# A change to a kernel

A Trainium2 kernel in raw Bass. Each change is traced through the code before it is run; then its result is given, and at the end why.

## The inputs

The reference program's inputs, by name, type and shape:

~~~text
x: float32 [16, 256, 256]
ctx_1024: float32 [16, 256, 256]
g_xattn: float32 [1]
g_ffn: float32 [1]
L0_xattn_w_q: float32 [256, 256]
L0_xattn_b_q: float32 [256]
L0_xattn_w_k: float32 [256, 256]
L0_xattn_b_k: float32 [256]
L0_xattn_w_v: float32 [256, 256]
L0_xattn_b_v: float32 [256]
L0_xattn_w_o: float32 [256, 256]
L0_xattn_b_o: float32 [256]
L0_ffn_conf_w: float32 [8, 256]
L0_ffn_conf_b: float32 [8]
L0_ffn_gate_w: float32 [8, 1024, 256]
L0_ffn_up_w: float32 [8, 1024, 256]
L0_ffn_down_w: float32 [8, 256, 1024]
L0_ffn_wealth: float32 [8]
~~~

## The kernel

This version passes the check below. Parts that the changes do not touch are left out, as marked.

~~~python
import concourse.bass as bass
from concourse import mybir
from contextlib import ExitStack
BATCHES, SEQ, D = 16, 256, 256
HEADS, DK = 16, 16
EXPERTS, INNER = 8, 1024
P = 128
TOKENS = BATCHES * SEQ
HC = D // P
QT = SEQ // P
SLOT = 32
GROUPS = HEADS * SLOT // P
# ... lines 13 to 17 left out
TILE = 256
TT = TILE // P
FIRST = P
REGION = TOKENS + TILE
STAGES = 3
EARLY = 2
# ... lines 24 to 32 left out
WCOLS = 3 * HC * INNER
# ... lines 34 to 41 left out
def build_program(nc, x, ctxT, wq, wk, wv, wo, bq, bk, bv, bo, confT, conf_b, wealth, g_attn, g_ffn,
                  gate_T, up_T, down_T, ident, tri, expert_row, expert_no, token_no, ones_at, pick_rows, pad_rows, out):
    disp = nc.dram_tensor("dispatched", [EXPERTS * REGION, ROW], fp32, kind="Internal").ap()
    with ExitStack() as keep:
        def sb(stack, name, shape, dt=fp32):
            return stack.enter_context(nc.sbuf_tensor(name, shape, dt))
        def sem(name):
            return keep.enter_context(nc.semaphore(name))
        stage = [sb(keep, f"stage{i}", [P, WCOLS]) for i in range(EARLY)]
# ... lines 51 to 57 left out
        s_stage = [[sem(f"stage{b}_loaded{n}") for n in range(3)] for b in range(STAGES)]
        s_split = [sem(f"weights_split{n}") for n in range(3)]
        s_hi = sem("weights_hi")
        s_padded = [sem("low_experts_padded"), sem("high_experts_padded")]
        third = WCOLS // 3
        def load_third(eng, e, n, to):
            of = (gate_T, up_T, down_T)[n][e % EXPERTS]
            eng.dma_start(to[:, n * third:(n + 1) * third], of).then_inc(s_stage[e % STAGES][n], 16)
        *attention, handed = attention_stage(nc, sb, sem, load_third, stage, disp, out, x, ctxT, wq, wk, wv, wo,
                        bq, bk, bv, bo, confT, conf_b, wealth, g_attn, g_ffn, ident, tri,
                        expert_row, expert_no, token_no, ones_at, pick_rows, pad_rows, idn, pads, s_padded, counts, tiles)
        *experts, load_ahead = expert_stage(nc, sb, sem, load_third, disp, out, idn, tiles, stage, s_stage, s_hi, s_split, s_padded,
# ... lines 70 to 86 left out
class Alone:
    def __init__(self, eng, name, seen):
        self.eng, self.seen, self.register = eng, seen, eng.alloc_register(name)
    def wait_ge(self, semaphore, value):
        if not isinstance(value, int):
            self.eng.reg_mov(self.register, value)
            value = self.register
        self.eng.wait_ge(*self.seen)
        self.eng.wait_ge(semaphore, value)
def attention_stage(nc, sb_in, sem, load_third, stage, disp, out, x, ctxT, wq, wk, wv, wo,
                    bq, bk, bv, bo, confT, conf_b, wealth, g_attn, g_ffn, ident, tri,
                    expert_row, expert_no, token_no, ones_at, pick_rows, pad_rows, idn, pads, s_padded, counts, tiles):
    with ExitStack() as own:
# ... lines 100 to 108 left out
        x_all = sb("x_all", [P, BATCHES, QT, D])
# ... lines 110 to 129 left out
        tok = sb("tok", [P, BATCHES * QT], i32)
        tri_s = sb("tri_s", [P, P])
        before = sb("before", [P, P], f32r)
# ... lines 133 to 187 left out
        s = {n: sem(n) for n in names}
        misc_read = [sem(f"misc_read{n}") for n in range(MISC)]
# ... lines 190 to 192 left out
        class Use:
# ... lines 194 to 203 left out
            def free(self, eng, what):
                n, uses = self.place(what)
                if not (isinstance(uses, int) and uses == 0):
# ... lines 207 to 214 left out
        def units_before(b):
            last = isinstance(b, int) and b == BATCHES - 1
            return b * len(UNITS) + (2 * len(STACKS) if not last else len(STACKS))
        def unit(b, what):
            order = [n for n in UNITS if n not in STACKS] if isinstance(b, int) and b >= BATCHES - 2 else UNITS
            return units_before(b) + order.index(what)
        def is_last(b):
            return isinstance(b, int) and b == BATCHES - 1
# ... lines 223 to 243 left out
        ITER14 = Use(without(AHEAD), after_all(full_use(BATCHES - 3)))
# ... lines 245 to 247 left out
        def over_batches(eng, body):
            body(0, 0, ITER0, True, True, False, False)
            body(1, 1, ITER1, True, True, True, False)
            with eng.Fori(1, BATCHES // 2 - 1) as i:
                for b, par in ((i * 2, 0), (i * 2 + 1, 1)):
                    body(b, par, full_use(b), True, True, True, True)
            body(BATCHES - 2, 0, ITER14, False, True, True, True)
            body(BATCHES - 1, 1, ITER15, False, False, True, True)
        def of_batch(b, t):
            return x_all[:, bass.ds(b, 1), t, :].rearrange("p o d -> p (o d)")
        def is_first(b):
            return isinstance(b, int) and b == 0
# ... lines 260 to 268 left out
        def attention_over(eng):
            eng.wait_ge(s["counted"], 1)
            eng.wait_ge(s["second_ready"], BATCHES)
            eng.wait_ge(s["scattered"], BATCHES * 16 * 2 * QT)
            eng.wait_ge(s["x2_stored"], 16 * BATCHES)
# ... lines 274 to 280 left out
        def sync_attention(sp):
# ... lines 282 to 315 left out
            for b in range(2, BATCHES):
# ... lines 317 to 320 left out
            for e in range(EARLY):
                sp.dma_start(disp[e * REGION:e * REGION + FIRST], pads[:]).then_inc(s["first_rows_padded"], 16)
# ... lines 323 to 326 left out
            def body(b, par, use, ahead, nxt, back, late):
                if isinstance(b, int) and ahead:
# ... lines 329 to 336 left out
                if is_last(b):
                    sp.wait_ge(s["x2_stored"], 16 * (BATCHES - 2))
# ... lines 339 to 344 left out
            return (lambda: store_residual(BATCHES - 1, EPILOGUE), lambda: pad_experts(sp, range(EXPERTS // 2)))
        def tensor_attention(pe):
# ... lines 347 to 392 left out
            def write_unit(n):
                if not (isinstance(n, int) and n == 0):
# ... lines 395 to 422 left out
            def score(b, par, pair):
                if pair == 0:
                    pe.wait_ge(s["shifted"], b * (16 * HPP) + 16 * HPP)
                if has_two_homes(b) and pair > 0:
                    if pair == 1:
                        pe.wait_ge(s["max_taken"], BATCHES * HPAIRS)
# ... lines 429 to 509 left out
            def body(b, par, use, ahead, nxt, back, late):
# ... lines 511 to 516 left out
                if isinstance(b, int) and b < 2:
# ... lines 518 to 529 left out
                if isinstance(b, int) and ahead:
# ... lines 531 to 572 left out
            last_batch = BATCHES - 1
# ... lines 574 to 579 left out
            def count_rows():
                pe.wait_ge(s["rows_ready"], BATCHES)
# ... lines 582 to 588 left out
        def scalar_attention(act):
# ... lines 590 to 607 left out
            def norm_x2(b, par):
                act.wait_ge(s["ln2_scaled"], b + 1)
                if not (isinstance(b, int) and b < 2):
# ... lines 611 to 614 left out
            def read_whole(to, what, use):
                use.written(act, what)
                nc.scalar.activation(to, use.bank(what)[:], ACT.Copy).then_inc(use.freed(what), 1)
# ... lines 618 to 628 left out
            def read_pv(b, g):
                act.wait_ge(s["pv_done"], b * GROUPS + (g + 1))
                nc.scalar.activation(oS[:, g, :], pv[:, 0:SEQ], ACT.Copy).then_inc(s["pv_read"], 1)
# ... lines 632 to 637 left out
            def high_part(b, what, use):
# ... lines 639 to 641 left out
                nc.scalar.activation(high[what][:], dense[what][:], ACT.Copy).then_inc(s["high_chain"], 1)
            act.wait_ge(s["first_loaded"], 16 * NFIRST)
            nc.scalar.activation(bqs[:], bq_s[:], ACT.Copy, scale=DK ** -0.5).then_inc(s["consts_made"], 1)
# ... lines 645 to 694 left out
            def out_of_last():
                read_whole(oT[:], "TN", EPILOGUE)
                second_weight(BATCHES - 2)
            over_batches(act, body)
            return (out_of_last, lambda: norm_x2(BATCHES - 1, (BATCHES - 1) % 2), lambda: read_whole(x2T[:], "TX2", EPILOGUE),
                    lambda: sigmoid(EPILOGUE), lambda: second_weight(BATCHES - 1))
        def vector_attention(dve):
# ... lines 702 to 706 left out
            def stats_x(b):
                if isinstance(b, int) and b < 2:
                    dve.wait_ge(s["x_loaded"], b * 16 + 16)
                else:
                    dve.wait_ge(s["x_rest_loaded"], 16 * (BATCHES - 2))
# ... lines 712 to 746 left out
                V.tensor_tensor(w_rest[what][:], raw[:], w_high[what][:].bitcast(fp32), ALU.subtract).then_inc(s["w_split"], 1)
# ... lines 748 to 811 left out
            def space_early_experts(use):
                use.written(dve, "KNOWN")
                known = use.bank("KNOWN")[0:1, 0, 0:EARLY]
                V.tensor_scalar(extra[:], known, -1.0, float(FIRST), ALU.mult, ALU.add).then_inc(s["extra_known"], 1)
# ... lines 816 to 875 left out
                    residual(b - 1, use)
                max_of_next(4)
                if late:
                    positions(b - 2, par, use)
                max_of_next(5)
                max_of_next(6)
                max_of_next(7)
                if nxt:
                    read_maxima(b + 1, use)
                if back:
                    read_logits(b - 1, use)
            b = BATCHES - 1
            def out_of_last():
                norm_heads(b, 0, EPILOGUE)
                norm_heads(b, 1, EPILOGUE)
                first_choice(b - 1)
                second_choice(b - 1)
                residual(b, EPILOGUE)
                positions(b - 1, 1 - b % 2, EPILOGUE)
            def route_last():
                read_logits(b, EPILOGUE)
                first_choice(b)
                second_choice(b)
                positions(b, b % 2, EPILOGUE2)
            def count():
                EPILOGUE2.written(dve, "COUNT")
                link = chain(dve, "count_chain", 2, 0)
                link(V.tensor_copy(counts[:], EPILOGUE2.bank("COUNT")[:, 0, 0:EXPERTS]))
                link(V.tensor_scalar(tiles[:], EPILOGUE2.bank("COUNT")[:, 0, 0:EXPERTS], float(TILE - 1 - FIRST), None, ALU.add))
                V.tensor_single_scalar(tiles[:], tiles[:], TILE.bit_length() - 1, ALU.arith_shift_right).then_inc(s["counted"], 1)
            over_batches(dve, body)
            return out_of_last, route_last, count
        def gpsimd_attention(pool, load_ahead):
            G = nc.gpsimd
            alone = Alone(pool, "pool_awaited", (s["half_made"], 1))
            def scale_of(b, name, stats_ready, mv_, rstd_, shift_, done):
                alone.wait_ge(s[stats_ready], b + 1)
                link = chain(alone, name, 3, b)
                link(G.tensor_scalar(rstd_[:], mv_[:, :, 1], EPS, None, ALU.add))
                link(G.tensor_tensor(rstd_[:], rstd_[:], minus_half[:], ALU.pow))
                link(G.tensor_tensor(shift_[:], mv_[:, :, 0], rstd_[:], ALU.mult))
                G.tensor_scalar(shift_[:], shift_[:], -1.0, None, ALU.mult).then_inc(s[done], 1)
            def scale_x(b):
                scale_of(b, "scale_chain", "ln_stats", mv, rstd, shift, "ln_scaled")
            def add_bias(b):
                pool.wait_ge(s["ln_done"], b * QT + QT)
                xb = x_all[:, bass.ds(b, 1)].rearrange("p o t d -> p (o t) d")
                G.tensor_tensor(xb, xb, bo_s[:].unsqueeze(1).to_broadcast([P, QT, D]), ALU.add).then_inc(s["bias_added"], 1)
            def split_ctx(c, par, use):
                alone.wait_ge(s["ctx_loaded"], c * 16 + 16)
                use.written(alone, "V")
                G.tensor_copy(c_high[par][:], cT[par][:]).then_inc(s["ctx_high_made"], 1)
                alone.wait_ge(s["ctx_high_made"], c - 2)
                G.tensor_tensor(c_rest[par][:], cT[par][:], c_high[par][:].bitcast(fp32), ALU.subtract).then_inc(s["ctx_split"], 1)
            def split(b, what, use, units):
                use.read(alone, what)
                if not is_first(b):
                    alone.wait_ge(s["unit_written"], units)
                G.tensor_copy(high[what][:], dense[what][:]).then_inc(s["high_chain"], 1)
                alone.wait_ge(s["high_chain"], b * 2 + (1 if what == "K" else 2))
                G.tensor_tensor(rest[what][:], dense[what][:], high[what][:].bitcast(fp32),
                                ALU.subtract).then_inc(s["q_split" if what == "Q" else "k_split"], 1)
            def scatter(b, par):
                alone.wait_ge(s["rows_ready"], b + 1)
                for t in range(QT):
                    for c in range(2):
                        pool.indirect_dma_start(disp, bass.IndirectOffsetOnAxis(posi[:, c, t:t + 1], axis=0),
                                                row[par][:, t, :], None).then_inc(s["scattered"], 16)
            G.memset(minus_half[:], -0.5).then_inc(s["half_made"], 1)
            pool.wait_ge(s["half_made"], 1)
            scale_x(0)
            scale_x(1)
            pool.wait_ge(s["consts_loaded"], 16 * NCONST)
            pool.wait_ge(s["consts_made"], 2)
            G.tensor_scalar(bo_s[:], bo_s[:], tg[:, 0:1], None, ALU.mult).then_inc(s["values_made"], 1)
            pool.wait_ge(s["values_made"], 1)
            add_bias(0)
            add_bias(1)
            pool.wait_ge(s["first_rows_padded"], 16 * EARLY)
            def body(b, par, use, ahead, nxt, back, late):
# ... lines 956 to 963 stand in the diff
                if ahead:
                    scale_x(b + 2)
                    split(b + 2, "K", use, units_before(b) + (UNITS.index("K1") + 1 - len(UNITS)))
                if isinstance(b, int) and b == 1:
                    split_ctx(3, 1, use)
                if ahead and not is_first(b):
# ... lines 970 to 978 stand in the diff
                    scatter(b - 2, par)
                if ahead:
                    add_bias(b + 2)
            def scatter_next_to_last():
                scatter(BATCHES - 2, BATCHES % 2)
            def scatter_last():
                scatter(BATCHES - 1, (BATCHES - 1) % 2)
                pad_experts(pool, range(EXPERTS // 2, EXPERTS))
            over_batches(pool, body)
            scale_of(BATCHES - 1, "scale2_chain", "ln2_stats", mv2, rstd2, shift2, "ln2_scaled")
            return scatter_next_to_last, scatter_last
        handed = dict(over=attention_over, s=s, units=units_before(BATCHES - 1) + sum(n not in STACKS for n in UNITS))
        return sync_attention, tensor_attention, scalar_attention, vector_attention, gpsimd_attention, handed
def expert_stage(nc, sb_in, sem, load_third, disp, out, idn, tiles, stage, s_stage, s_hi, s_split, s_padded,
                 early_weight, early_token, note, handed):
    with ExitStack() as own:
        def sb(name, shape, dt=fp32):
            return sb_in(own, name, shape, dt)
        xg = sb("xg", [P, TT, ROW])
        x_early = sb("x_early", [P, HC, EARLY * FIRST])
        silu = [sb(f"silu{i}", [P, 2, TILE]) for i in range(2)]
        h = [sb(f"h{i}", [P, 2, TILE]) for i in range(2)]
        hT = [sb(f"hT{i}", [P, IC // 2, FIRST]) for i in range(2)]
        y = sb("y", [P, TT, D])
        sb("gap0", [P, 176])
        stages = stage + [sb(f"stage{i}", [P, WCOLS]) for i in range(EARLY, STAGES)]
        sb("gap1", [P, 32])
        x_full = sb("x_full", [P, HC, FIRST])
        x_hi = sb("x_hi", [P, HC, TILE], f32r)
        x_lo = sb("x_lo", [P, HC, TILE], f32r)
        y_rest = sb("y_rest", [P, TT, D])
        h_hi = sb("h_hi", [P, IC, TILE], f32r)
        sb("gap2", [P, 224])
        split = sb("w_split", [P, 2, WCOLS], f32r)
        hi, lo = split[:, 0, :], split[:, 1, :]
        sb("gap3", [P, 32])
        h_lo = sb("h_lo", [P, IC, TILE], f32r)
        weight = sb("weight", [P, TT])
        token = sb("token", [P, TT], i32)
        noted_weight = sb("noted_weight", [P, TT])
        noted_token = sb("noted_token", [P, TT], i32)
        gate = [own.enter_context(nc.psum_tensor(f"gate{i}", [P, 2, TILE], fp32)) for i in range(2)]
        up = [own.enter_context(nc.psum_tensor(f"up{i}", [P, 2, TILE], fp32)) for i in range(2)]
        turned = own.enter_context(nc.psum_tensor("turned", [P, HC, TILE], fp32))
        down = [own.enter_context(nc.psum_tensor(f"down{i}", [P, 512], fp32)) for i in range(TT)]
        flip = own.enter_context(nc.psum_tensor("flip", [P, IC // 2, FIRST], fp32))
# ... lines 1025 to 1030 stand in the diff
        s_moved = sem("weights_and_tokens_moved")
        s_pair = sem("gate_up_written")
        s_silu = sem("silu_done")
        s_made = sem("gate_up_empty")
        s_hhi = sem("h_hi_ready")
        s_hlo = sem("h_lo_ready")
        s_flip = sem("h_turned")
        s_flipped = sem("h_turned_read")
        s_down = sem("down_written")
        s_y_rest = sem("down_rest_read")
        s_y = sem("down_read")
        s_added = sem("added")
        s_first_added = sem("first_added")
        s_own_hi = [sem(f"expert{e}_weights_hi") for e in range(EARLY)]
        s_own_split = [[sem(f"expert{e}_weights_split{n}") for n in range(3)] for e in range(EARLY)]
        third = WCOLS // 3
        HALVES = [(0, 0), (1, 0), (0, 1), (1, 1), (2, 0), (2, 1)]
        def part(n, half):
            start = n * third + half * (third // 2)
            return slice(start, start + third // 2)
        def weights(of, mat):
            return of[:, mat * third:(mat + 1) * third].rearrange("p (c n) -> p c n", c=IC if mat == 2 else HC)
        def wait_stage(eng, e, n):
            eng.wait_ge(s_stage[e % STAGES][n], 16 * (e // STAGES + 1))
        ORDER = [*range(EARLY, EXPERTS), *range(EARLY)]
        def splits_before(e):
            return e - EARLY
        def firsts_by(e):
            return e + 1 if e >= EARLY else EXPERTS
        def over_tiles(eng, name, first, rest, before_rest=None):
            r = eng.alloc_register(name)
            eng.reg_mov(r, 0)
            for e in ORDER:
                if e >= EARLY:
                    before = eng.snap(r)
                    first(e, before, before + e)
                count = eng.value_load(tiles[0:1, e:e + 1], min_val=0, max_val=TOKENS // TILE)
                with eng.If(count > 0):
                    if before_rest:
                        before_rest(e, eng.snap(r))
                    with eng.Fori(0, count) as j:
                        done = eng.snap(r)
                        rest(e, j, done, done + firsts_by(e))
                        eng.reg_add(r, r, 1)
            return eng.snap(r)
        def over_tiles_hinted(eng, name, first, rest, before_rest):
            r = eng.alloc_register(name)
            has_rest = eng.alloc_register(name + "_has_rest")
            eng.reg_mov(r, 0)
            for e in ORDER:
                count = eng.value_load(tiles[0:1, e:e + 1], min_val=0, max_val=TOKENS // TILE)
                eng.reg_alu(has_rest, count, 1, op=ALU.min)
                to_branch = eng.mark_branch_hint_location(hint=has_rest)
                if e >= EARLY:
                    before = eng.snap(r)
                    first(e, before, before + e)
                body, end = f"{name}_rest_{e}", f"{name}_end_{e}"
                eng.br_lt(count, 1, on_true=end, on_false=body).branch_hint(to_branch)
                with nc.body(body, valid_engines=[eng.engine]):
                    before_rest(e, eng.snap(r))
                    with eng.Fori(0, count) as j:
                        done = eng.snap(r)
                        rest(e, j, done, done + firsts_by(e))
                        eng.reg_add(r, r, 1)
                nc.switch_bb(end)
            return eng.snap(r)
        def early_bank(of, e, half):
            return of[(e + half) % 2]
        def load_slot(pool, e):
            for n in range(3):
                load_third(pool, e, n, stages[e % STAGES])
        def sync_experts(sp, store_last, pad_low):
            def load_rows(first_row):
                sp.dma_start(xg[:], disp[bass.ds(first_row, TILE)].rearrange("(t p) d -> p t d", p=P)).then_inc(s_rows, 16)
            def first(e, r, n):
                sp.wait_ge(s_noted, n)
                if e == EXPERTS // 2:
                    sp.wait_ge(s_padded[1], 16 * (EXPERTS // 2))
                load_rows(e * REGION)
            def rest(e, j, r, n):
                sp.wait_ge(s_noted, n)
                load_rows(j * TILE + (e * REGION + FIRST))
            for e in range(EARLY):
                sp.dma_start(xg[:, e], disp[e * REGION:e * REGION + FIRST]).then_inc(s_rows, 16)
            store_last()
            pad_low()
            sp.wait_ge(s["pads_stored"], 16)
            attention_over(sp)
            sp.wait_ge(s_padded[0], 16 * (EXPERTS // 2))
            done = over_tiles(sp, "sp_count", first, rest)
            sp.wait_ge(s_noted, done + EXPERTS)
            load_rows(0)
        def tensor_experts(pe, turn_last_heads, turn_last_normed, project_last_out, turn_last_x2, last_logits,
                           last_ranks, count_rows):
            mm = nc.tensor.matmul
            def turn_rows(after_load, tiles_turned=1):
                pe.wait_ge(s_rows, after_load)
                for t in range(TT):
                    for c in range(HC):
                        last = nc.tensor.transpose(turned[:, c, t * P:(t + 1) * P], xg[:, t, c * P:(c + 1) * P], idn[:])
                last.then_inc(s_turned, tiles_turned)
            def gate_up(pair, n):
                pe.wait_ge(s_made, n * PAIRS + (pair + 1))
                for mat, bank in ((0, gate[pair % 2]), (1, up[pair % 2])):
                    for i in range(2):
                        cols = slice((2 * pair + i) * P, (2 * pair + i + 1) * P)
                        terms = [(w, r, c) for w, r in ((hi, x_hi), (hi, x_lo), (lo, x_hi)) for c in range(HC)]
                        for m, (w, r, c) in enumerate(terms):
                            last = mm(bank[:, i, :], weights(w, mat)[:, c, cols], r[:, c, :],
                                      start=m == 0, stop=m == len(terms) - 1)
                last.then_inc(s_pair, 1)
            def contract(pair, r_before, n):
                pe.wait_ge(s_hlo, r_before * PAIRS + (pair + 1))
                if pair == 0:
                    pe.wait_ge(s_y, n * TT)
                for i in (2 * pair, 2 * pair + 1):
                    for t in range(TT):
                        rows, cols = slice(t * P, (t + 1) * P), slice(2 * third + i * D, 2 * third + (i + 1) * D)
                        mm(down[t][:].rearrange("p (n d) -> p n d", n=2), h_hi[:, i, rows], split[:, :, cols],
                           start=i == 0, stop=False, skip_group_check=True)
                        last = mm(down[t][:, 0:D], h_lo[:, i, rows], hi[:, cols],
                                  start=False, stop=i == IC - 1, skip_group_check=True)
                if pair == PAIRS - 1:
                    last.then_inc(s_down, 1)
            def rest(e, j, r, n):
                pe.wait_ge(s_xlo, n + (1 - EARLY))
                gate_up(0, n)
                gate_up(1, n)
                gate_up(2, n)
                contract(0, r, n)
                gate_up(3, n)
                contract(1, r, n)
                turn_rows(n * 16 + 32)
                contract(2, r, n)
                contract(3, r, n)
            def before_rest(e, r):
                for n in range(3):
                    if e < EARLY:
                        pe.wait_ge(s_own_split[e][n], 2)
                    else:
                        pe.wait_ge(s_split[n], 2 * (splits_before(e) + 1))
            def first_gate_up(e, half, n):
                pe.wait_ge(s_made, n * PAIRS + (half + 1))
                w = stages[e % STAGES]
                for mat, bank in ((0, gate[half]), (1, up[half])):
                    if half == 0:
                        wait_stage(pe, e, mat)
                    for c in range(HC):
                        last = mm(bank[:].rearrange("p a b -> p (a b)"), x_full[:, c, :],
                                  weights(w, mat)[:, c, half * (INNER // 2):(half + 1) * (INNER // 2)],
                                  start=c == 0, stop=c == HC - 1)
                last.then_inc(s_pair, 2)
            def flip_h(e, half, n):
                pe.wait_ge(s_made, n * PAIRS + (2 * half + 4))
                pe.wait_ge(s_flipped, 2 * e + half)
                for i in range(IC // 2):
                    last = nc.tensor.transpose(flip[:, i, :], h[half][:].rearrange("p a b -> p (a b)")[:, i * P:(i + 1) * P], idn[:])
                last.then_inc(s_flip, 1)
            def first_contract(e, half, pieces):
                pe.wait_ge(s_flipped, 2 * e + half + 1)
                w = weights(stages[e % STAGES], 2)
                for i in pieces:
                    at = half * (IC // 2) + i
# ... lines 1194 to 1203 stand in the diff
                first_contract(e, 0, (0, 1))
                flip_h(e, 1, n)
                first_contract(e, 0, (2, 3))
                first_contract(e, 1, range(IC // 2)).then_inc(s_down, 1)
            def early_product(e, half, mat):
                if mat == 0 and half == 0:
                    pe.wait_ge(s_xhi, EARLY)
                    for n in range(2):
                        wait_stage(pe, e, n)
                for c in range(HC):
                    last = mm(early_bank((gate, up)[mat], e, half)[:].rearrange("p a b -> p (a b)"),
                              x_early[:, c, e * FIRST:(e + 1) * FIRST],
                              weights(stages[e], mat)[:, c, half * (INNER // 2):(half + 1) * (INNER // 2)],
                              start=c == 0, stop=c == HC - 1)
                if mat == 1:
                    last.then_inc(s_pair, 2)
            def early_flip(e, half):
                pe.wait_ge(s_made, e * PAIRS + (2 * half + 4))
                if half == 1:
                    pe.wait_ge(s_flipped, 2 * e + 1)
                for i in range(IC // 2):
                    last = nc.tensor.transpose(early_bank(gate, e, 0)[:].rearrange("p a b -> p (a b)")[:, i * P:(i + 1) * P],
                                               h[half][:].rearrange("p a b -> p (a b)")[:, i * P:(i + 1) * P], idn[:])
                last.then_inc(s_flip, 1)
            def early_contract(e, half, pieces):
                wait_stage(pe, e, 2)
                pe.wait_ge(s_flipped, 2 * e + half + 1)
                w = weights(stages[e], 2)
                for i in pieces:
                    at = half * (IC // 2) + i
                    last = mm(early_bank(up, e, 0)[:].rearrange("p a b -> p (a b)")[:, 0:D], hT[half][:, i, :], w[:, at, :],
                              start=at == 0, stop=at == IC - 1)
                return last
            turn_last_heads()
            pe.wait_ge(s["unit_read"], handed["units"])
            turn_rows(16 * EARLY, EARLY)
            turn_last_normed()
            early_product(0, 0, 0)
            project_last_out()
            early_product(0, 0, 1)
            early_product(0, 1, 0)
            early_product(0, 1, 1)
            turn_last_x2()
            early_flip(0, 0)
            last_logits()
            early_contract(0, 0, (0, 1))
            early_flip(0, 1)
            early_contract(0, 0, (2, 3))
            early_contract(0, 1, range(IC // 2)).then_inc(s_down, 1)
            last_ranks()
            early_product(1, 0, 0)
            count_rows()
            early_product(1, 0, 1)
            pe.wait_ge(s_y, TT)
            early_product(1, 1, 0)
            early_product(1, 1, 1)
            early_flip(1, 0)
            early_contract(1, 0, (0, 1))
            early_flip(1, 1)
            early_contract(1, 0, (2, 3))
            early_contract(1, 1, range(IC // 2)).then_inc(s_down, 1)
            pe.wait_ge(s_y, EARLY * TT)
            pe.wait_ge(s_flipped, 2 * EARLY)
            turn_rows(16 * EARLY + 16)
            over_tiles_hinted(pe, "pe_count", first, rest, before_rest)
# ... lines 1269 to 1275 stand in the diff
                    act.wait_ge(s_pair, n * PAIRS + (pair + 1))
                    nc.scalar.activation(silu[pair % 2][:], gate[pair % 2][:], ACT.Silu).then_inc(s_silu, 1)
                    act.wait_ge(s_made, n * PAIRS + (pair + 3))
                    nc.scalar.activation(h_hi[:, 2 * pair:2 * pair + 2, :], h[pair % 2][:], ACT.Copy).then_inc(s_hhi, 1)
                high_of_rows(n + 2)
            def round_part(e, m, half, done):
                wait_stage(act, e, m)
                nc.scalar.activation(hi[:, part(m, half)], stages[e % STAGES][:, part(m, half)], ACT.Copy).then_inc(done, 1)
            def before_rest(e, r):
                if e < EARLY:
                    act.wait_ge(s_down, r + EXPERTS)
                    for m in range(3):
                        act.wait_ge(s_split[m], 2 * splits_before(EXPERTS))
                    for m, half in HALVES:
                        round_part(e + EXPERTS, m, half, s_own_hi[e])
            def first(e, r, n):
                def round_weights(*halves):
                    for m, half in halves:
                        round_part(e, m, half, s_hi)
                def first_silu(half):
                    act.wait_ge(s_pair, n * PAIRS + (2 * half + 2))
                    nc.scalar.activation(silu[half][:], gate[half][:], ACT.Silu).then_inc(s_silu, 2)
                def read_flip(half):
                    act.wait_ge(s_flip, 2 * e + half + 1)
                    nc.scalar.activation(hT[half][:], flip[:], ACT.Copy).then_inc(s_flipped, 1)
                round_weights(*HALVES[:3])
                first_silu(0)
                act.wait_ge(s_down, n)
                round_weights(*HALVES[3:5])
                first_silu(1)
                read_flip(0)
                round_weights(*HALVES[5:])
                read_flip(1)
                high_of_rows(n + 2)
            def early_silu(e, half):
                act.wait_ge(s_pair, e * PAIRS + (2 * half + 2))
                nc.scalar.activation(silu[half][:], early_bank(gate, e, half)[:], ACT.Silu).then_inc(s_silu, 2)
            def read_early_flip(e, half):
                act.wait_ge(s_flip, 2 * e + half + 1)
                nc.scalar.activation(hT[half][:], early_bank(gate, e, 0)[:].rearrange("p a (b c) -> p (a b) c", c=FIRST),
                                     ACT.Copy).then_inc(s_flipped, 1)
            act.wait_ge(s_turned, EARLY)
            nc.scalar.activation(x_early[:], turned[:], ACT.Copy).then_inc(s_xhi, EARLY)
            out_of_last()
            early_silu(0, 0)
            norm_last()
            early_silu(0, 1)
            read_last_x2()
            read_early_flip(0, 0)
            last_sigmoid()
            read_early_flip(0, 1)
            last_second_weight()
            early_silu(1, 0)
            early_silu(1, 1)
            read_early_flip(1, 0)
            read_early_flip(1, 1)
            high_of_rows(EARLY + 1)
            over_tiles(act, "act_count", first, rest, before_rest)
        def vector_experts(dve, out_of_last, route_last, count):
            V = nc.vector
            def rest_of_rows(done):
                dve.wait_ge(s_xhi, done)
                V.tensor_tensor(x_lo[:], turned[:], x_hi[:].bitcast(fp32), ALU.subtract).then_inc(s_xlo, 1)
            def note_rows(e):
# ... lines 1340 to 1351 stand in the diff
                note_rows(e)
                dve.wait_ge(s_flipped, 2 * firsts_by(e))
                for pair in range(PAIRS):
                    dve.wait_ge(s_silu, n * PAIRS + (pair + 1))
                    V.tensor_tensor(h[pair % 2][:], silu[pair % 2][:], up[pair % 2][:], ALU.mult).then_inc(s_made, 1)
                    dve.wait_ge(s_hhi, r * PAIRS + (pair + 1))
                    V.tensor_tensor(h_lo[:, 2 * pair:2 * pair + 2, :], h[pair % 2][:],
                                    h_hi[:, 2 * pair:2 * pair + 2, :].bitcast(fp32), ALU.subtract).then_inc(s_hlo, 1)
                next_rows(r, n, firsts_by(e))
                for t in range(TT):
                    V.tensor_scalar(y_rest[:, t, :], down[t][:, D:2 * D], weight[:, t:t + 1], None, ALU.mult).then_inc(s_y_rest, 1)
                for t in range(TT):
                    dve.wait_ge(s_y_rest, r * TT + (t + 1))
                    V.scalar_tensor_tensor(y[:, t, :], down[t][:, 0:D], weight[:, t:t + 1], y_rest[:, t, :],
                                           ALU.mult, ALU.add).then_inc(s_y, 1)
            def rest_part(e, m, half, done):
                V.tensor_tensor(lo[:, part(m, half)], stages[e % STAGES][:, part(m, half)],
                                hi[:, part(m, half)].bitcast(fp32), ALU.subtract).then_inc(done[m], 1)
            def before_rest(e, r):
                if e < EARLY:
                    for i, (m, half) in enumerate(HALVES):
                        dve.wait_ge(s_own_hi[e], i + 1)
                        rest_part(e + EXPERTS, m, half, s_own_split[e])
            def rest_of_weights(e, *halves):
                for m, half in halves:
                    dve.wait_ge(s_hi, len(HALVES) * splits_before(e) + HALVES.index((m, half)) + 1)
                    rest_part(e, m, half, s_split)
            def first(e, r, n):
                def first_h(half):
                    dve.wait_ge(s_flipped, 2 * e)
                    dve.wait_ge(s_silu, n * PAIRS + (2 * half + 2))
                    V.tensor_tensor(h[half][:], silu[half][:], up[half][:], ALU.mult).then_inc(s_made, 2)
                note_rows(e)
                rest_of_weights(e, *HALVES[:2])
                first_h(0)
                rest_of_weights(e, *HALVES[2:4])
                first_h(1)
                rest_of_weights(e, *HALVES[4:])
                next_rows(r, n, e)
                V.tensor_scalar(y[:, 0, :], down[0][:, 0:D], weight[:, 0:1], None, ALU.mult).then_inc(s_y, TT)
            def early_h(e, half):
                if e > 0:
                    dve.wait_ge(s_flipped, 2 * e)
                dve.wait_ge(s_silu, e * PAIRS + (2 * half + 2))
                V.tensor_tensor(h[half][:], silu[half][:], early_bank(up, e, half)[:], ALU.mult).then_inc(s_made, 2)
            def early_y(e):
                dve.wait_ge(s_down, e + 1)
                V.tensor_scalar(y[:, e, :], early_bank(up, e, 0)[:].rearrange("p a b -> p (a b)")[:, 0:D], early_weight[:, e:e + 1],
                                None, ALU.mult).then_inc(s_y, TT)
            out_of_last()
            V.memset(note[:], 0.0).then_inc(s_made, 2)
            dve.wait_ge(s_rows, 16 * EARLY)
            dve.wait_ge(s_xhi, EARLY)
            V.tensor_copy(early_token[:, 0:EARLY], xg[:, 0:EARLY, TOKCOL].bitcast(i32))
            for e in range(EARLY):
                last = V.tensor_copy(early_weight[:, e:e + 1], xg[:, e, COMB + e:COMB + e + 1])
            last.then_inc(s_noted, EARLY)
            early_h(0, 0)
            early_h(0, 1)
            route_last()
            dve.wait_ge(s_noted, EARLY)
            early_y(0)
            count()
            early_h(1, 0)
            early_h(1, 1)
            early_y(1)
            attention_over(dve)
            rest_of_rows(EARLY + 1)
            over_tiles(dve, "dve_count", first, rest, before_rest)
        def gpsimd_experts(pool, scatter_next_to_last, scatter_last):
            alone = Alone(pool, "pool_awaited2", (s_stage[0][0], 16))
            def wait_added(firsts, r, t=0):
                alone.wait_ge(s_added, r * (16 * TT) + 16 * (t + 1))
                pool.wait_ge(s_first_added, 16 * (firsts - 1))
            def load_weights(e):
                load_slot(pool, e)
            scatter_next_to_last()
            scatter_last()
            def add_early(e, done):
                pool.wait_ge(s_y, e * TT + TT)
# ... lines 1432 to 1434 left out
            pool.wait_ge(s["x2_stored"], 16 * BATCHES)
# ... lines 1436 to 1442 left out
            def first(e, r, n):
# ... lines 1444 to 1446 left out
                else:
                    for m in range(3):
                        pool.wait_ge(s_split[m], 2 * splits_before(e))
# ... lines 1450 to 1464 left out
def kernel(x, ctx_1024, g_xattn, g_ffn, L0_xattn_w_q, L0_xattn_b_q, L0_xattn_w_k, L0_xattn_b_k,
# ... lines 1466 to 1496 left out
    arrays = {
        "x": a(x),
        "ctxT": np.ascontiguousarray(a(ctx_1024)[[*range(BATCHES), BATCHES - 1]].transpose(0, 2, 1)),
# ... lines 1500 to 1530 left out
    return result.results[0]["out"][:TOKENS].reshape(BATCHES, SEQ, D)
~~~

## The check

Each version is built for the chip and then run in the instruction-level simulator with its race detector on. The run must end, and the outputs must be finite and agree with the reference within bounds. A version can fail by a data race, a semaphore race, a deadlock, NaN or inf, wrong values, a read of memory that it has not written, or a refusal by the build. The simulator fills memory that was never written with NaN and refuses most reads of bytes that still belong to an earlier tile.

## Change 1, to the kernel above

~~~diff
--- before.py
+++ after.py
@@ -956,8 +956,9 @@
                 if isinstance(b, int) and b >= BATCHES - 2:
                     pool.wait_ge(s["shifted"], (b + 1) * (16 * HPP))
                     if b == BATCHES - 2:
-                        for n in range(3):
-                            load_third(pool, 0, n, stage[0])
+                        for e in range(EARLY):
+                            for n in range(3):
+                                load_third(pool, e, n, stage[e])
                     else:
                         pool.wait_ge(s["x2_stored"], 16 * (BATCHES - 2))
                         load_ahead(pool)
@@ -970,9 +971,6 @@
                     split_ctx(b + 3, 1 - par, use)
                 if back:
                     scale_of(b - 1, "scale2_chain", "ln2_stats", mv2, rstd2, shift2, "ln2_scaled")
-                if isinstance(b, int) and b == BATCHES - 2:
-                    for n in range(3):
-                        load_third(pool, 1, n, stage[1])
                 if ahead:
                     split(b + 2, "Q", use, units_before(b))
                 if late:
@@ -1025,6 +1023,7 @@
         attention_over, s = handed["over"], handed["s"]
         s_rows = sem("rows_loaded")
         s_turned = sem("rows_turned")
+        s_xfull = sem("x_full_ready")
         s_xhi = sem("x_hi_ready")
         s_xlo = sem("x_lo_ready")
         s_noted = sem("weights_and_tokens_noted")
@@ -1194,10 +1193,11 @@
                     last = mm(down[0][:, 0:D], hT[half][:, i, :], w[:, at, :], start=at == 0, stop=at == IC - 1)
                 return last
             def first(e, r, n):
-                pe.wait_ge(s_xlo, n + (1 - EARLY))
+                pe.wait_ge(s_xfull, n + (1 - EARLY))
                 first_gate_up(e, 0, n)
                 first_gate_up(e, 1, n)
                 flip_h(e, 0, n)
+                pe.wait_ge(s_xlo, n + (1 - EARLY))
                 turn_rows(n * 16 + 32)
                 wait_stage(pe, e, 2)
                 pe.wait_ge(s_y, n * TT)
@@ -1269,7 +1269,7 @@
         def scalar_experts(act, out_of_last, norm_last, read_last_x2, last_sigmoid, last_second_weight):
             def high_of_rows(done):
                 act.wait_ge(s_turned, done)
-                nc.scalar.activation(x_full[:], turned[:, :, 0:FIRST], ACT.Copy)
+                nc.scalar.activation(x_full[:], turned[:, :, 0:FIRST], ACT.Copy).then_inc(s_xfull, 1)
                 nc.scalar.activation(x_hi[:], turned[:], ACT.Copy).then_inc(s_xhi, 1)
             def rest(e, j, r, n):
                 for pair in range(PAIRS):
@@ -1340,12 +1340,12 @@
                 V.tensor_copy(noted_token[:], xg[:, :, TOKCOL].bitcast(i32))
                 V.tensor_copy(noted_weight[:], xg[:, :, COMB + e]).then_inc(s_noted, 1)
             def next_rows(r, n, firsts):
+                rest_of_rows(n + 2)
                 dve.wait_ge(s_noted, n + 1)
                 dve.wait_ge(s_added, r * (16 * TT) + 16)
                 dve.wait_ge(s_first_added, 16 * (firsts - 1))
                 V.tensor_copy(token[:], noted_token[:])
                 V.tensor_copy(weight[:], noted_weight[:]).then_inc(s_moved, 1)
-                rest_of_rows(n + 2)
                 dve.wait_ge(s_moved, n + (1 - EARLY))
                 dve.wait_ge(s_down, n + 1)
             def rest(e, j, r, n):
~~~

### Trace

1. Diff, in order.
 - Pool body, b = 14: the three `load_third(pool, 1, n, stage[1])` DMAs move up behind the stage[0] loads, ahead of `scale_of(13, ...)`. They touch stage[1] and `s_stage[1][n]`.
 - New semaphore `s_xfull`.
 - PE `first`: the opening wait becomes `s_xfull >= n-1`; the `s_xlo` wait goes between `flip_h(e, 0, n)` and `turn_rows`.
 - ACT `high_of_rows`: the `x_full` copy increments `s_xfull` by 1.
 - DVE `next_rows`: `rest_of_rows(n + 2)` (`turned`, `x_hi`, `x_lo`) moves ahead of the `s_noted`, `s_added` and `s_first_added` waits.

2. stage[1] load. The wait kept before it is `shifted >= 15*16*HPP`. The removed position also followed the `ln2_stats >= 14` wait and the scale2 chain inside `scale_of(13)`. Does anything live in stage[1] until then? `stage` is allocated on `keep`, while attention buffers go on the inner stack `own`, so allocation alone gives no overlap. The parameter `stage` is needed by `load_third` itself. A deliberate view of stage[1] in the omitted attention lines cannot be excluded, but no printed line makes one. Each `s_stage[1][n]` still receives one 16 from e = 1, and `wait_stage(pe, 1, n)` wants 16. The next load of this slot, e = 4, gives 32 and is in the later expert code.

3. `s_xfull` counts. EARLY = 2. `high_of_rows(3)` before the loop gives 1; tile n = 2 waits 2+(1-2) = 1. Each tile, first or rest, calls `high_of_rows(n+2)` once, so n = 3 waits 2 and tile n waits n-1. ACT is the only incrementer. The increment sits on the producing copy, so it fires at completion. PE reads only `x_full` in `first_gate_up`, so `x_hi` need not be ready.

4. Could ACT overwrite `x_full` under the early matmuls? Its next write follows `act.wait_ge(s_turned, done)`, fed by `turn_rows`, which PE issues after both `first_gate_up` calls. The Trainium skill's TensorE page states that MATMULs complete in program order, so those reads are over.

5. Did the old `s_xlo` wait protect gate or up banks? `first_gate_up` waits `s_made >= 4n+1` and `4n+2`. Before tile n the total reaches 4n+2: 2 from the memset and 4 per tile. After a rest tile, 4n+1 means pair 2 (bank 0) was multiplied, and that product waited for `s_silu`; 4n+2 covers bank 1. After a first tile, 4n is too low and 4n+2 covers both halves. For n = 2, 9 needs `early_h(1,1)`; the early flip and contract results in gate[1] and up[1] are covered by `s_flipped >= 4` and `s_y >= 4`. These banks are free.

6. `flip_h(e,0)` now may precede x_lo completion. It writes `flip` after `s_flipped >= 2e`, and reads h[0] after `s_made >= 4n+4`; neither involves `turned`.

7. `turned` itself: `turn_rows` overwrites it. ACT reads it before `s_xhi`, DVE reads it after `s_xhi` and raises `s_xlo`. The moved wait `s_xlo >= n-1` stands directly before `turn_rows`, so both readers have finished. `rest` keeps its original wait.

8. DVE moved read: `rest_of_rows(n+2)` waits `s_xhi >= n+2`. For n = 2 that is 4: 2 early, 1 pre-loop, 1 after this tile's turn. PE's turn needs `s_rows >= 64`, which SP supplies after `s_noted >= 3`. `note_rows(e)` provides that before `next_rows`. No cycle there. x_lo's previous PE readers precede the turn, in `rest` as well.

9. Does ACT need something DVE now issues later? In `first`, `high_of_rows` follows `read_flip(1)`, needing PE's second flip: `s_made >= 4n+6` (after `first_h(1)`), `s_stage`, and `s_y >= n*TT` from the previous tile. All precede `next_rows` in DVE order. In `rest`, all four pair products precede it too. Pool's adds depend on the previous tile's `s_y`, likewise done. The first-tile wait chain closes without a loop.

10. Token and weight copies still stand behind `s_noted`, `s_added` and `s_first_added`; `s_moved >= n-1` still precedes the scaling. The copy from `noted_*` happens before the next `note_rows`, with the `s_moved` wait between. xg is not read in this span, so the next row load disturbs nothing.

11. One more semaphore is requested against the 256 on the core, of which some are reserved. The printed lists are below that, though the attention names are omitted.

12. Weighing: no printed access loses its order. The riskiest is PE overwriting `turned` while DVE forms `x_lo`, closed by the moved `pe.wait_ge(s_xlo, n + (1 - EARLY))`. Residual doubt lies in unseen use of stage[1]. Forecast: the version passes.

Verdict before the run: it passes the check (chance of passing: 87 in 100).

### Result

The version failed with a data race.

~~~text
RaceCondition: Single-core race (core 0)
WRITE(w_split) without proper synchronization with prior op READ(w_split) which is DVE instruction #987, but this WRITE is only synchronized with DVE instructions through #986.
Prior Instruction I-6845 : DVE TensorTensor wait:S[weights_hi]>=11 out=[dt.float32r@w_split_set+10240:[[12288, 128], [1, 1024]]] in=[dt.float32@stage0_set+4096:[[6144, 128], [1, 1024]], dt.float32@w_split_set+4096:[[12288, 128], [1, 1024]]] op=AluOpType.subtract  update:S[weights_split2]++1
Current Instruction I-5070 : ACT Activation wait:S[stage1_loaded2]>=32 out=[dt.float32r@w_split_set+4096:[[12288, 128], [1, 1024]]] in=[dt.float32@stage1_set+4096:[[6144, 128], [1, 1024]], 0, 1, 0] func=ActivationFunctionType.Copy  update:S[weights_hi]++1
~~~

## Trying a fix

The write is ACT's `round_part(4, 2, 0, s_hi)`: stage1, `weights` part (2,0) at element 4096. The prior read is DVE's `rest_part` of that part for expert 3: `s_hi` >= 6+5 = 11. Formerly PE's opening `s_xlo` wait put `first_gate_up` of expert 4, hence `s_pair` and `first_silu(0)`, behind all of DVE's expert 3 splits. Changing it to `s_xfull` cut that. Without a rest tile, `s_made` >= 4n+1 now proves only the product in `first_h(1)`, which precedes `HALVES[4:]`; `s_down` adds nothing. Parts 0 to 3 stay ordered by the products; (2,1) follows `read_flip(0)` and the next `first_h(0)`. ACT must await the preceding `s_split[2]` pair. Waiting there leaves PE's early start intact.

~~~diff
--- before.py
+++ after.py
@@ -1302,4 +1302,6 @@
                 first_silu(0)
                 act.wait_ge(s_down, n)
+                if e > EARLY:
+                    act.wait_ge(s_split[2], 2 * splits_before(e))
                 round_weights(*HALVES[3:5])
                 first_silu(1)
~~~

For expert 4 the wait is `s_split[2]` >= 2, met only after both expert 3 reads of matrix 2. Those need `s_hi` 11 and 12, which ACT raised in the preceding `first`, so no cycle appears. The next increments need rounds behind this wait, so the count is safe. Expert 2 has no preceding split and skips it. No space or semaphore is added. The remaining risk is another order that `s_xlo` gave to left-out lines; passing is likely. Chance of passing: 85 in 100.

The patched version passed the check.

The pass confirms that ordering the overwrite after the splits removes the race; the patched version was not run on a chip. The forecast's "`s_split[2]` >= 2" for expert 4 is false: `splits_before(4)` is 2, so it waits for 4. This cures the fault, but holds back part (1,1), already ordered, as well; a wait between the two rounds of `HALVES[3:5]` would leave that part free. The try's "must await the preceding `s_split[2]` pair" also asks for more than the fault needs: for (2, 0) the first of the pair, a count of 3 for expert 4, is enough, since `read_flip(0)` already orders (2, 1).

## Why change 1 failed

The deciding rule is the message's: a write must be synchronized with the earlier read. That order had reached ACT through PE's old opening wait.

On a chip the overlap can occur, but by the code the torn `lo` is dead. Only `rest` uses `lo`, and when it runs, `before_rest` makes PE wait for `s_split` before the matmuls behind `s_down`. Output harm is therefore not expected; not run on a chip.

The trace in hindsight. No step visited `hi` and `lo`. Step 5 asked "Did the old `s_xlo` wait protect gate or up banks?" and steps 6 and 7 added `flip` and `turned`. They treated the wait as guarding only what PE itself touches. What ACT learned from it through `s_pair` was never listed.

Step 12's "no printed access loses its order" is false. Walking ACT's `first` round by round, and asking for each which wait puts it behind DVE's read for the preceding expert, would have shown it. `HALVES[:3]` have `read_flip(1)` of the preceding expert and `HALVES[5:]` has `read_flip(0)`; the round between `act.wait_ge(s_down, n)` and `first_silu(1)` has no such wait for (2, 0).

The counts in steps 3, 5 and 8 hold when recomputed. Step 2's stage[1] move is not named by the message, and the patched version keeps it.

To carry over. When a wait on one engine is delayed or swapped for a weaker semaphore, list what other engines inferred from that engine's later increments. Recheck every buffer they read or overwrite, for the path with and without the conditional tiles.
